# A change to a kernel

A Trainium2 kernel in raw Bass. Each change is traced through the code before it is run; then its result is given, and at the end why.

## The inputs

From the reference program:

~~~python
kernel_name = 'mk_gnn_resnorm_d2_gnn_r8_118ed0'
~~~

The reference program's inputs, by name, type and shape:

~~~text
x: float32 [6250, 256]
src: int32 [106250]
dst: int32 [106250]
edge_weight: float32 [106250]
edge_weight_n2: float32 [106250]
L0_gnn_gamma: float32 [256]
L0_gnn_beta: float32 [256]
L0_gnn_W_in: float32 [256, 256]
L0_gnn_b_in: float32 [256]
L0_gnn_W_out: float32 [256, 256]
L0_gnn_b_out: float32 [256]
L0_gnn_W_x2i: float32 [512, 512]
L0_gnn_b_x2i: float32 [512]
L0_gnn_W_h2h: float32 [256, 512]
L1_gnn_weight: float32 [256, 256]
L1_gnn_bias: float32 [256]
~~~

## The kernel

This version passes the check below. Parts that the changes do not touch are left out, as marked.

~~~python
import concourse.bass as bass
import concourse.mybir as mybir
from contextlib import ExitStack
P = 128
N, D, E = 6250, 256, 106250
NT = -(-N // P)
NTP = NT + 1
FULL = N // P
TAIL = N - FULL * P
CPG = 4
GE = CPG * P
NG = -(-(E // GE + NT) // 8) * 8
# ... lines 13 to 24 left out
FIRST = 20
GATES = 3
RING = 4
LAST_ROWS = 8
LAST_HOTS = 6
LAST_SUMS = 4
PARTS = E // GE + NT
GATHERED = NG_PLAIN
FREED = GATHERED - LAST_ROWS
UNIT_BITS = 9
FIRST_END = E // GE
EPS = 1e-5
F32 = mybir.dt.float32
BF16 = mybir.dt.bfloat16
I32 = mybir.dt.int32
ALU = mybir.AluOpType
ACT = mybir.ActivationFunctionType
AX = mybir.AxisListType
class Chain:
    def __init__(self, engine, semaphore, base=0):
        self.engine, self.semaphore, self.base, self.n = engine, semaphore, base, 0
    def __call__(self, instruction):
        instruction.then_inc(self.semaphore, 1)
        self.n += 1
        self.engine.wait_ge(self.semaphore, self.base + self.n)
def need(engine, semaphore, value):
    if not isinstance(value, int) or value > 0:
        engine.wait_ge(semaphore, value)
def is_tile(t):
    return not isinstance(t, int) or 0 <= t < NT
def over_tiles(engine, step, after=0, lag=1, turn=2):
    peeled = -(-lag // turn)
    for t in range(turn * peeled):
        step(t, t % turn)
    with engine.Fori(peeled, FULL // turn) as i:
        for s in range(turn):
            step(turn * i + s, s)
    for t in range(FULL, FULL + 1 + after):
        step(t, t % turn)
def gnn_program(nc, x, src, dst, edge_weight, edge_weight_n2, gamma, beta, w_in, b_in, w_out, b_out,
                w_x2i, b_x2i, w_h2h, w_l1, b_l1, out):
    ctx = ExitStack()
    with ctx:
        def sb(name, shape, dt=F32):
            return ctx.enter_context(nc.sbuf_tensor(name, shape, dt))
        def dram(name, shape, dt=F32):
            return nc.dram_tensor(name, shape, dt, kind="Internal").ap()
        class Semaphores(dict):
            def __missing__(self, name):
                self[name] = ctx.enter_context(nc.semaphore(name))
                return self[name]
        S = Semaphores()
        const_rows = dram("const_rows", [2, 2 * D])
        x1_table = dram("x1_table", [NT * P, D])
        group_row = dram("group_row", [NG], I32)
# ... lines 80 to 85 stand in the diff
        COLUMNS_W = 4 * D + 7 * NC
        arena = sb("arena", [P, COLUMNS_W + X_AT + 4160])
        columns, work = arena[:, 0:COLUMNS_W], arena[:, COLUMNS_W:COLUMNS_W + X_AT + 4160]
        def area(at, shape, dt=F32):
            n = 1
            for d in shape:
                n *= d
            v = work[:, at:at + n]
            if len(shape) == 2:
                v = v.rearrange("p (a b) -> p a b", b=shape[1])
            elif len(shape) == 3:
                v = v.rearrange("p (a b c) -> p a b c", b=shape[1], c=shape[2])
            return v if dt == F32 else v.bitcast(dt)
        flat_c = node_c[:, :, :].rearrange("p t d -> p (t d)")
        def part_c(k, n=1):
            return flat_c[:, k * NC:(k + n) * NC]
        win, mask, scan, rank, half_win, half_unit, upper_half, win_b = (part_c(k) for k in range(8))
        mask_i, scan_i = mask.bitcast(I32), scan.bitcast(I32)
        win_m, scan_m, rank_m, half_win_m, upper_m = (v[:, 0:NM] for v in (win, scan, rank, half_win, upper_half))
        mask_im, scan_im = mask_i[:, 0:NM], scan_i[:, 0:NM]
        kept, rest_cnt = sb("kept", [P, NX]), sb("rest_cnt", [P, NTP // 2])
        rest_code = kept[:, :]
        rec = part_c(8, 4).rearrange("p (c k) -> p c k", k=4)
        reload = part_c(8, 4).rearrange("p (h q k) -> p h q k", h=2, k=4)
        rec_put = sb("rec_put", [P, RING, 4])
        wio = columns[:, 0:4 * D].rearrange("p (k n) -> p k n", k=2)
        slot_f, src_f, place = (columns[:, 4 * D + k * NC:4 * D + (k + 1) * NC] for k in range(3))
        slot, src_id = slot_f.bitcast(I32), src_f.bitcast(I32)
        raw_si, raw_di = area(0, [NC], I32), area(NC, [NC], I32)
        raw_place = slot_f
        raw = [area(2 * NC, [NC]), half_unit, area(X_AT - 2 * NC, [NC]), area(X_AT - NC, [NC])]
        carried = columns[:, 4 * D + 3 * NC:4 * D + 7 * NC].rearrange("p (c k) -> p c k", k=RW)
        BACK_W = 2 * CPG * PARTS
        back = columns[:, 0:BACK_W].rearrange("p (c k) -> p c k", k=2)
        wx = sb("wx", [P, 4, 2 * D])
        wh = sb("wh", [P, 2, 2 * D])
        back_id = wh[:, :, :].rearrange("p k n -> p (k n)").bitcast(I32)[:, 0:2 * NU]
        w1 = sb("w1", [P, 2, D])
        gamma_b, beta_b, b1_b = sb("gamma_b", [P, D]), sb("beta_b", [P, D]), sb("b1_b", [P, D])
        place_lines = w1[:, :, :].rearrange("p k d -> p (k d)").bitcast(BF16)
        ident_lines = b1_b[:, 0:P // 2].bitcast(BF16)
        bias_b = sb("bias_b", [P, 4 * D])
        bio_b, bx_b = bias_b[:, 0:2 * D], bias_b[:, 2 * D:4 * D]
        mean_b, scale_b = sb("mean_b", [P, D]), sb("scale_b", [P, D])
        eps_c = sb("eps_c", [P, 1])
        dev = sb("dev", [P, 2])
        ident, ones, upper = sb("ident", [P, P]), sb("ones", [P, P]), sb("upper", [P, P])
        iota = sb("iota", [P, P])
        iota_w = sb("iota_w", [P, NTP])
        iota_u = flat_c[:, 12 * NC:12 * NC + NU]
# ... lines 136 to 143 left out
        free_row = tile_tabs[0:1, 0:FREED].bitcast(I32)
        basew, diag = sb("basew", [P, NTP]), sb("diag", [P, NTP])
        endcol = sb("endcol", [P, 1])
        unit_id = row_of(10, 0)
        endcol_g = sb("endcol_g", [P, 1])
        part_wins = sb("part_wins", [1, PARTS // 4], I32)
        two_dests = sb("two_dests", [1, NU // 2], I32)
        dlow, dhigh = sb("dlow", [P, 2]), sb("dhigh", [P, 2])
        dlowi, dwini = sb("dlowi", [P, 2], I32), sb("dwini", [P, 2], I32)
        wide, widest = sb("wide", [P, 2]), sb("widest", [P, 1])
        flag = sb("flag", [1, 1], I32)
        low_tab = sb("low_tab", [1, NG], I32)
        low_two = sb("low_two", [1, NG // 2], I32)
        four_wins = sb("four_wins", [1, NU // 4], I32)
        wins_f = part_c(11)[0:1, 0:NU // 4]
        parts_f = part_c(11)[0:1, 2 * P:2 * P + PARTS // 4]
        pair_row = sb("pair_row", [1, NU // 2], I32)
        zeros = sb("zeros", [P, 1, MW])
        stage = sb("stage", [P, RING, CPG], I32)
        bn6, mv, rstd = sb("bn6", [P, 2, 6]), sb("mv", [P, 4, 2]), sb("rstd", [P, 4, 1])
        mv_all, rstd_all = kept[:, 0:2 * NT].rearrange("p (t k) -> p t k", k=2), kept[:, 2 * NT:3 * NT]
        big = area(0, [RING, CPG, MW])
        hot_at = RING * CPG * MW
        hot = area(hot_at, [2, CPG, P])
        hot_b = [area(hot_at + 1024 + k * GE, [CPG, P]) for k in range(2)] + [v.rearrange("p (a b) -> p a b", b=P) for v in (bio_b, bx_b)]
        hot_w = area(hot_at + 1024, [2, CPG, P])
        hot_ahead = area(hot_at + 4928, [GE])
        tab = area(hot_at + 2048, [RING, D])
        extra = hot_at + 3584
        cx, cg, ct = (area(extra + a, [n]) for a, n in ((0, D), (D, 3 * D), (4 * D, D)))
        pair = area(hot_at + 2048, [RING, 4, MW])
        gates_in = columns[:, 8 * D:8 * D + GATES * 4 * D].rearrange("p (k n) -> p k n", k=GATES)
        ub, gb = area(2048, [2, 2 * D]), area(3072, [2, 2 * D])
        st = area(hot_at, [2, 4, P])
        node_rows = area(hot_at + 2048, [2, D])
        result = wx[:, :, :].rearrange("p k (u d) -> p (k u) d", d=D)
        xn, hn = area(hot_at + 1024, [2, D]), area(hot_at + 1536, [2, D])
        shifted = area(hot_at + 1024, [2, 2 * D])
        mean_t = area(hot_at + 2048, [2, P])
        turned = area(hot_at + 1024, [4, 2, P])
        last_hot = [hot[:, k, :, :] for k in range(2)] + [area(hot_at + 2304 + k * GE, [CPG, P]) for k in range(LAST_HOTS - 2)]
        last_rows = arena[:, BACK_W:BACK_W + LAST_ROWS * CPG * D].rearrange("p (k c) -> p k c", k=LAST_ROWS)
        assert LAST_ROWS & LAST_ROWS - 1 == 0 and BACK_W <= 4 * D + NC and BACK_W + LAST_ROWS * CPG * D <= COLUMNS_W + 2048
        assert PARTS % (4 * RING) == 0 and PARTS <= NG
        slot_row = low_tab[0:1, 0:PARTS]
        parts_i, parts_n = (area(hot_at + 4928 + k * PARTS, [PARTS])[0:1, :] for k in range(2))
        xs, xt = area(X_AT, [RING, 2 * D]), area(X_AT + 3904, [D])
        shift_t, bio_t, w_t = area(X_AT + 2048, [2, P]), area(X_AT + 2304, [4, P]), area(X_AT + 2880, [8, P])
        const_row = xs[0:1, 2:4, :]
        in_sums = node_a[:, :, :].rearrange("p t d -> p (t d)").rearrange("p (k n) -> p k n", k=2)
# ... lines 194 to 199 stand in the diff
            return hot[:, h, :, :].rearrange("p a b -> p (a b)")
        def halves(v):
            return v.rearrange("p (k n) -> p k n", k=2)
        def bank(name, n=1):
            return ctx.enter_context(nc.psum_tensor(name, [P, n * 2 * D], F32))
        banks23, banks67 = bank("ps23", 2), bank("ps67", 2)
        ps = [bank("ps0"), bank("ps1")] + [banks23[:, k * 2 * D:(k + 1) * 2 * D] for k in range(2)] + [bank("ps4"), bank("ps5")]
        ps += [banks67[:, k * 2 * D:(k + 1) * 2 * D] for k in range(2)]
        unit, picked = banks23[:, 0:NM], banks67[:, 0:NM]
        numbers_in, numbers_out = banks67[:, NM:NM + P], ps[6][:, D + P:2 * D]
        def tile_of(table, t, d=D):
            return table[:, bass.ds(t, 1), 0:d].rearrange("p o d -> p (o d)")
        def row_view(v):
            return v.rearrange("(o n) -> o n", o=1)
        edges = ((src, raw_si, "ends_loaded"), (dst, raw_di, "ends_loaded"),
                 (edge_weight, raw[2], "weight_loaded"), (edge_weight_n2, raw[3], "weight_loaded"))
        PLAIN, ALL = NG_PLAIN // RING, NG // RING
        PAIRS = NU // 2
        def pairs_of(g):
            done = [(n * PAIRS + RING * (PLAIN - FIRST) - 1) // (RING * (PLAIN - FIRST)) for n in (g - RING * FIRST, g + 1 - RING * FIRST)]
            return list(range(max(done[0], 0), min(done[1], PAIRS)))
        PACKED = NTP // 2
        LOW_BITS, WIN_BITS = 13, 6
        RANKED = 14
# ... lines 224 to 229 stand in the diff
        SUMMED = FULL // (2 * RING)
        SQUARED = SUMMED + 1 + FULL // 4
        SHIFTS = SQUARED + 5
        XPAIRS = FULL // 2
        X_SHIFT = 1 + XPAIRS // RING
        PREP = RANKED
        BATCHES = -(-NT // RING)
        TURN_LAG, WEIGH_LAG, FINAL_LAG = 2, 3, 4
        def final_sum(t):
            return ps[6 + t % 2][:, 0:D]
        def whole_by(t):
            return FIRST_END + t
        def finals_of(g, lag):
            return [t for t in range(NT) if min(whole_by(t) + lag, LAST) == g]
        def batch(b):
            return range(b * RING, min((b + 1) * RING, NT))
        message_units = messages.rearrange("(n p j) c -> n p (j c)", p=P, j=UR // P)
        def units_of(engine, q):
            v = engine.value_load(pair_row[0:1, bass.ds(q, 1)]).with_bounds(min_val=0, max_val=(NU - NT) * (1 + (1 << UNIT_BITS)))
            return [(v & ((1 << UNIT_BITS) - 1)).with_bounds(min_val=0, max_val=NU - NT),
                    (v >> UNIT_BITS).with_bounds(min_val=0, max_val=NU - NT)]
        def scales_of(g):
            return [b for b in range(BATCHES) if batch(b)[-1] in finals_of(g - 1, FINAL_LAG)]
        block = ctx.enter_context(nc.Block())
        @block.sync
        def _(sp):
            sp.wait_ge(S["pads_set"], 1)
            full2 = (E - P * GE) // GE
            even = full2 // 16 * 16
            for a, to, loaded in edges:
                v = to.rearrange("p (h q) -> p h q", h=2)
                rows = a[0:(P + full2) * GE].rearrange("(g q) -> g q", q=GE)
                sp.dma_start(v[:, 0, :], rows[0:P, :]).then_inc(S[loaded], 16)
                sp.dma_start(v[0:even, 1, :], rows[P:P + even, :]).then_inc(S[loaded], 16)
            sp.wait_ge(S["flagged"], 1)
            general = nc.sync.value_load(flag[0:1, 0:1], min_val=0, max_val=1)
            with sp.If(general):
                sp.wait_ge(S["re_empty"], 1)
                for g in range(NG // 16):
                    sp.dma_start(records[g * 16 * GE:(g + 1) * 16 * GE, :].rearrange("(p q) k -> p (q k)", p=P),
                                 rec[:, 0:16 * GE // P, :].rearrange("p q k -> p (q k)")).then_inc(S["re_cleared"], 16)
                sp.wait_ge(S["re_put"], 16 * NC)
                rv = records.rearrange("(h g q) k -> h g (q k)", h=2, q=GE)
                for hh in range(2):
                    sp.dma_start(reload[:, hh, :, :].rearrange("p q k -> p (q k)"), rv[hh]).then_inc(S["re_loaded"], 16)
            sp.wait_ge(S["lows"], 1)
            sp.dma_start(group_row.rearrange("(h g) -> g h", h=2), dlowi[:, :],
                         allow_slow_non_contiguous=True).then_inc(S["low_tabs"], 16)
            sp.wait_ge(S["low_tabs"], 16)
            sp.dma_start(low_tab[:, :], row_view(group_row)).then_inc(S["low_tabs"], 16)
            sp.wait_ge(S["low_tabs"], 32)
            def x_load(q, s):
                sp.dma_start(xs[:, s, :].rearrange("p (t d) -> p t d", t=2),
                             x[2 * q * P:(2 * q + 2) * P, :].rearrange("(t p) d -> p t d", p=P)).then_inc(S[f"xs_loaded{s}"], 16)
            sp.dma_start(xt[0:TAIL, :], x[FULL * P:N, :]).then_inc(S["xt_loaded"], 16)
            for q in range(XPAIRS):
                need(sp, S["x_used"], q - RING + 1)
                x_load(q, q % RING)
            for q in range(XPAIRS):
                need(sp, S["x_used"], XPAIRS - RING + q + 1 if q < RING else 0)
                need(sp, S["x_sq_used"], q - RING + 1)
                x_load(q, q % RING)
            sp.wait_ge(S["const_made"], 1)
            sp.dma_start(const_rows.rearrange("(o k) n -> o (k n)", o=1), const_row.rearrange("p k n -> p (k n)")).then_inc(S["const_moved"], 16)
            sp.wait_ge(S["const_moved"], 16)
            def out_loads(g, s):
                need(sp, S["out_mm"], g - RING + 1)
                r = nc.sync.value_load(low_tab[0:1, bass.ds(g, 1)]).with_bounds(min_val=0, max_val=N - P)
                sp.dma_start(tab[:, s, :], x[bass.ds(r, P), :]).then_inc(S[f"out_load{s}"], 16)
            def out_turn(i, first=False):
                for s in range(RING):
                    out_loads(RING * i + s, s)
                    if first and s == 1:
                        sp.wait_ge(S["prep_mm"], 4)
                        sp.dma_start(cx, x[0:P, :]).then_inc(S["cx_loaded"], 16)
                        sp.wait_ge(S["slots_ready"], 1)
                        sp.dma_start(in_w_row.rearrange("p (k d) -> p k d", d=D),
                                     zeros[0:1, :, 0:D].broadcast_to([1, NTP * P // D, D])).then_inc(S["row_cleared"], 16)
                    if s == (3 if first else 2) and is_tile(i):
                        sp.wait_ge(S["c_h"], i + 1)
                        sp.wait_ge(S["c_turned"], i + 1)
                        if isinstance(i, int) and i + 1 == FULL:
                            sp.dma_start(cx[0:TAIL, :], x[FULL * P:N, :]).then_inc(S["cx_loaded"], 16)
                        elif is_tile(i + 1):
                            sp.dma_start(cx, x[bass.ds((i + 1) * P, P), :]).then_inc(S["cx_loaded"], 16)
                    if s == 3 and is_tile(i):
                        sp.wait_ge(S["c_sum"], i + 1)
                        sp.dma_start(gate_rows[bass.ds(i * P, P), :], cg).then_inc(S["c_stored"], 16)
            out_turn(0, first=True)
            for i in range(1, FULL - 1):
                out_turn(i)
            for i in range(FULL - 1, PLAIN):
                out_turn(i)
            with sp.If(general):
# ... lines 324 to 329 stand in the diff
                for k in range(RING):
                    sp.wait_ge(S[f"sent{k}"], 16 * CPG * ALL)
            def back_load(q, k):
                need(sp, S["back_mm"], 2 * (q - RING + 1))
                need(sp, S["back_kept"], 2 * (q - RING + 1))
                units = units_of(nc.sync, q)
                for u in range(2):
                    sp.dma_start(pair[:, k, 2 * u:2 * u + 2, :].rearrange("p j c -> p (j c)"),
# ... lines 338 to 343 stand in the diff
            def gates_load(t, s):
                need(sp, S["gate_sums"], t - GATES + 1)
                need(sp, S["xn_made"], t - GATES + 1)
                sp.dma_start(gates_in[:, s, 0:3 * D], gate_rows[bass.ds(t * P, P), :]).then_inc(S[f"gates_load{s}"], 16)
                if isinstance(t, int) and t == FULL:
                    sp.dma_start(gates_in[0:TAIL, s, 3 * D:4 * D], x[FULL * P:N, :]).then_inc(S[f"gates_load{s}"], 16)
                else:
                    sp.dma_start(gates_in[:, s, 3 * D:4 * D], x[bass.ds(t * P, P), :]).then_inc(S[f"gates_load{s}"], 16)
            sp.wait_ge(S["w_turned"], 1)
            sp.dma_start(w1[:, :, :], w_l1.rearrange("(k p) n -> p k n", p=P)).then_inc(S["weights"], 16)
            sp.dma_start(b1_b[:, :], row_view(b_l1).broadcast_to([P, D])).then_inc(S["weights"], 16)
            sp.wait_ge(S["c_stored"], 16 * NT)
            sp.wait_ge(S["sums_done"], 1)
            sp.dma_start(const_b.rearrange("p k n -> p (k n)"),
                         const_rows.rearrange("(o k) n -> o (k n)", o=1).broadcast_to([P, 4 * D])).then_inc(S["const_moved"], 16)
            def x1_store(k, n=SPAN):
                sp.wait_ge(S["x1_made"], k * SPAN + n)
                sp.dma_start(x1_table[bass.ds(k * (SPAN * P), n * P), :].rearrange("(t p) d -> p t d", p=P),
                             node_c[:, bass.ds(k * SPAN, n), 0:D]).then_inc(S["x1_stored"], 16)
            for t in range(3 * SPAN):
                gates_load(t, t % GATES)
            with sp.Fori(3, SPANS) as i:
                for s in range(SPAN):
                    gates_load(SPAN * i + s, s % GATES)
                    if s == SPAN - 1:
                        x1_store(i - 3)
            gates_load(FULL, 0)
            for k in range(SPANS - 3, SPANS - 1):
                x1_store(k)
            x1_store(SPANS - 1, SPAN + 1)
            for g in range(GATHERED):
                sp.wait_ge(S[f"second_rows{g % LAST_ROWS}"], (g // LAST_ROWS + 1) * 16 * CPG)
                sp.sem_inc(S["second_landed"], 1)
                if 0 <= g - 3 < FREED:
                    done = nc.sync.value_load(free_row[0:1, g - 3:g - 2], min_val=1, max_val=LAST)
                    sp.wait_ge(S["second_mm"], done)
                    sp.sem_inc(S["second_freed"], 1)
            sp.wait_ge(S["result_stored0"], 16 * (BATCHES // 2 + 2))
            sp.wait_ge(S["result_stored1"], 16 * (BATCHES // 2))
        @block.gpsimd
        def _(pool):
            link = Chain(pool, S["constants"])
            nc.gpsimd.memset(ones[:, :], 1.0)
            link(nc.gpsimd.memset(ident[:, :], 0.0))
            link(nc.gpsimd.affine_select(out=ident[:, :], in_=ident[:, :], compare_op=ALU.not_equal, fill=1.0,
                                         base=0, pattern=[[-1, P]], channel_multiplier=1))
            link(nc.gpsimd.affine_select(out=upper[:, :], in_=ones[:, :], compare_op=ALU.is_gt, fill=0.0,
                                         base=0, pattern=[[1, P]], channel_multiplier=-1))
            nc.gpsimd.memset(zeros[:, :, :], 0.0)
            nc.gpsimd.memset(eps_c[:, :], EPS)
# ... lines 394 to 422 left out
            for g in range(RING * FIRST):
                if g >= RING:
                    pool.wait_ge(S["in_mm"], g - RING + 1)
# ... lines 426 to 440 left out
            for g in range(RING * FIRST, NG_PLAIN):
                if g < RING * (FIRST + 1):
                    pool.wait_ge(S[f"sent{g % RING}"], 16 * CPG * PLAIN)
                else:
                    pool.wait_ge(S["in_mm"], g - RING + 1)
# ... lines 446 to 480 left out
        def _(act):
# ... lines 482 to 495 left out
            for d, s in ((wio[:, :, 0:D], w_in.rearrange("(k p) n -> p k n", p=P)),
# ... lines 497 to 499 left out
                         (gamma_b[:, :], row_view(gamma).broadcast_to([P, D])),
                         (beta_b[:, :], row_view(beta).broadcast_to([P, D])),
                         (bio_b[:, 0:D], row_view(b_in).broadcast_to([P, D])),
                         (bio_b[:, D:2 * D], row_view(b_out).broadcast_to([P, D])),
                         (bx_b, row_view(b_x2i).broadcast_to([P, 2 * D]))):
# ... lines 505 to 528 left out
            nc.scalar.activation(ident_lines, ident[:, :], ACT.Copy)
# ... lines 530 to 560 left out
            for i in range(PREP + 5, FIRST - 1):
                scale_turn(i)
            for s in range(RING - 1):
                in_scale(FIRST - 1, s)
# ... lines 565 to 582 left out
            in_scale(FIRST - 1, RING - 1)
# ... lines 584 to 606 left out
            act.wait_ge(S["w_turned"], 1)
# ... lines 608 to 611 left out
            for g in range(RING * FIRST, NG_PLAIN):
# ... lines 613 to 704 left out
        def _(pe):
            pe.wait_ge(S["constants"], 5)
            pe.wait_ge(S["widest"], 1)
            nc.tensor.matmul(ps[6][:, 0:1], ones[:, :], widest[:, :], start=True, stop=True).then_inc(S["widest"], 1)
            def place_sums(ready, done):
                pe.wait_ge(ready, 1)
                nc.tensor.matmul(ps[6][:, 0:NTP], upper[:, :], cnt[:, :], start=True, stop=True)
                nc.tensor.matmul(ps[6][:, P:P + NTP], ones[:, :], cnt[:, :], start=True, stop=True).then_inc(done, 1)
# ... lines 713 to 717 left out
            with pe.If(general):
                for n in range(8):
                    if n:
                        pe.wait_ge(S["re_copied"], n)
                    for j in range(CPG):
                        last = nc.tensor.transpose(ps[6][:, j * P:(j + 1) * P], by_chunk(raw[n // 2])[:, n % 2, j, :], ident[:, :])
# ... lines 724 to 726 left out
                for j in range(CPG):
                    last = nc.tensor.transpose(ps[6][:, j * P:(j + 1) * P], by_chunk(raw[0])[:, 1, j, :], ident[:, :])
                last.then_inc(S["re_turned"], 1)
            pe.wait_ge(S["edges_final"], 1)
            def turn(to, v, half, turned):
                for j in range(CPG):
                    last = nc.tensor.transpose(to[:, j * P:(j + 1) * P], by_chunk(v)[:, half, j, :], ident[:, :])
# ... lines 734 to 743 left out
            def in_mm(i, s):
# ... lines 745 to 747 left out
                need(pe, S["in_added"], g - 1)
# ... lines 749 to 752 left out
                last.then_inc(S["in_mm"], 1)
            def in_turn(i, after=None):
                for s in range(RING):
                    in_mm(i, s)
                    if after:
                        after(i, s)
            def x_sum(i, s):
                pe.wait_ge(S[f"xs_loaded{s}"], 16 * i)
                nc.tensor.matmul(ps[0][:, :], ones[:, :], xs[:, s, :], start=isinstance(i, int) and i == 1 and s == 0, stop=False).then_inc(S["x_used"], 1)
            def x_square_sum(i, s):
                pe.wait_ge(S["x_sq"], RING * (i - X_SHIFT) + s - 1)
                nc.tensor.matmul(ps[1][:, :], ones[:, :], xs[:, (s - 2) % RING, :], start=isinstance(i, int) and i == X_SHIFT and s == 2,
# ... lines 765 to 768 left out
            def last_square_sums(i, s):
                if s < 2:
                    x_square_sum(i, s)
                elif s == 2:
                    pe.wait_ge(S["x_sq"], XPAIRS + 1)
                    nc.tensor.matmul(ps[1][:, 0:D], ones[0:TAIL, :], xs[0:TAIL, 0, 0:D], start=False, stop=True).then_inc(S["x_sq_used"], 1)
# ... lines 775 to 779 left out
            nc.tensor.matmul(ps[0][:, 0:D], ones[0:TAIL, :], xt[0:TAIL, :], start=False, stop=True).then_inc(S["x_sum"], 1)
            in_turn(X_SHIFT, first_square_sums)
            def tile_sums():
                pe.wait_ge(S["counted"], 2)
                nc.tensor.matmul(ps[6][0:1, 0:NU], ones[0:NT, 0:1], mask[0:NT, 0:NU], start=True, stop=True)
                nc.tensor.matmul(ps[2][0:1, 0:FREED], ones[0:NT, 0:1], mask[0:NT, NU:NU + FREED], start=True, stop=True)
                nc.tensor.matmul(ps[3][0:1, 0:PARTS], ones[0:NT, 0:1], scan[0:NT, 0:PARTS], start=True, stop=True).then_inc(S["place_sums"], 1)
# ... lines 787 to 793 left out
            def turn_affine():
                pe.wait_ge(S["x_var"], 3)
                for k in range(2):
                    nc.tensor.transpose(ps[0][:, k * P:(k + 1) * P], scale_b[:, k * P:(k + 1) * P], ident[:, :])
                for k in range(2):
                    last = nc.tensor.transpose(ps[0][:, (2 + k) * P:(3 + k) * P], mean_b[:, k * P:(k + 1) * P], ident[:, :])
                last.then_inc(S["affine_turned"], 1)
            def shift_products():
# ... lines 802 to 806 left out
                for to, c in ((ps[3], 0), (ps[0], D)):
                    for k in range(2):
                        for m in range(2):
                            last = nc.tensor.transpose(to[:, (2 * k + m) * P:(2 * k + m + 1) * P],
                                                       wio[:, k, c + m * P:c + (m + 1) * P], ident[:, :])
                last.then_inc(S["prep_mm"], 1)
            def turn_biases():
                pe.wait_ge(S["biases"], 1)
                for k in range(4):
                    last = nc.tensor.transpose(ps[1][:, k * P:(k + 1) * P], bio_b[:, k * P:(k + 1) * P], ident[:, :])
# ... lines 817 to 832 left out
            for i in range(RANKED, FIRST - 1):
# ... lines 834 to 851 left out
            def out_turn(i, tiles, first=False):
                for s in range(RING):
                    g, h = RING * i + s, s % 2
                    if not (first and s < 2):
                        out_mm(g, h)
                    if s % 2:
                        pe.wait_ge(S["w_hot"], g + 1)
                        pe.wait_ge(S["out_carried"], g + 1)
                        need(pe, S["w_added"], g - 1)
                        if s == 1 and tiles:
                            pe.wait_ge(S["c_out"], i + 1)
                        for k in range(2):
                            for j in range(CPG):
                                last = nc.tensor.matmul(ps[4][0:1, k * P:(k + 1) * P], big[:, s - 1 + k, j, D + 1:D + 2], hot_w[:, k, j, :],
                                                        start=j == 0, stop=j == CPG - 1)
                            last.then_inc(S["w_mm"], 1)
                    if s == 0 and tiles:
                        pe.wait_ge(S["cx_loaded"], (i + 1) * 16)
                        need(pe, S["c_out"], i)
                        need(pe, S["w_added"], g)
                        for k in range(2):
                            last = nc.tensor.transpose(ps[4][:, (2 + k) * P:(3 + k) * P], cx[:, k * P:(k + 1) * P], ident[:, :])
                        last.then_inc(S["c_turned"], 1)
                    if s == 1 and tiles:
                        pe.wait_ge(S["c_out"], i + 1)
                        need(pe, S["c_sum"], i)
                        for k in range(2):
                            last = nc.tensor.matmul(ps[7][:, :], ct[:, k * P:(k + 1) * P], wh[:, k, :], start=k == 0, stop=k == 1)
                        last.then_inc(S["c_mm"], 1)
                    if g + 2 < NG_PLAIN:
                        spread_places(g + 2, ps[5])
                    elif NG_PLAIN <= g < NG - 1:
                        spread_places(g + 1, ps[5])
            pe.wait_ge(S["weights_copied"], 5)
            pe.wait_ge(S["base_chain"], 3 * PACKED + 1)
            spread_places(0, ps[6])
            in_mm(FIRST - 1, 0)
            out_mm(0, 0, hot_ahead)
            spread_places(1, ps[6])
            in_mm(FIRST - 1, 1)
            in_mm(FIRST - 1, 2)
            out_mm(1, 1, hot_flat(0))
            in_mm(FIRST - 1, RING - 1)
            pe.wait_ge(S["in_added"], RING * FIRST)
            out_turn(0, True, first=True)
            for i in range(1, NT):
                out_turn(i, True)
            for i in range(NT, PLAIN):
                out_turn(i, False)
            with pe.If(general):
                spread_places(NG_PLAIN, ps[5])
                for i in range(PLAIN, ALL):
# ... lines 904 to 912 stand in the diff
                    need(pe, S["back_added"], 2 * q + u - 3)
                    for j in range(2):
                        last = nc.tensor.matmul(ps[2 * (k % 2) + u][:, 0:SUMS], hot_b[k][:, 2 * u + j, :],
                                                pair[:, k, 2 * u + j, 0:SUMS], start=j == 0, stop=j == 1)
# ... lines 917 to 925 stand in the diff
            with pe.If(general):
                with pe.Fori(PLAIN, ALL) as i:
                    in_turn(i)
            def gates_step(t, s):
                if is_tile(t):
                    pe.wait_ge(S["e_rows"], t + 1)
                    need(pe, S["e_out"], t - 1)
                    for k in range(2):
                        last = nc.tensor.transpose(ps[s % 2][:, k * P:(k + 1) * P], node_rows[:, s % 2, k * P:(k + 1) * P], ident[:, :])
                    last.then_inc(S["e_turned"], 1)
                if is_tile(t - 1):
                    r, b = 1 - s % 2, 2 + (s - 1) % 3
                    pe.wait_ge(S["e_out"], t)
                    need(pe, S["gate_sums"], t - 3)
                    for k in range(4):
                        last = nc.tensor.matmul(ps[b][:, :], st[:, r, k, :], wx[:, k, :], start=k == 0, stop=k == 3)
                    last.then_inc(S["e_mm"], 1)
            over_tiles(pe, gates_step, 1, turn=SPAN)
            def x1_sums(i, s):
                pe.wait_ge(S["x1_made"], NT)
                t = 2 * (RING * i + s)
                nc.tensor.matmul(ps[6][:, :], ones[:, :], node_c[:, t:t + 2, 0:D], start=t == 0, stop=False)
            def last_x1_sum():
                nc.tensor.matmul(ps[6][:, 0:D], ones[0:TAIL, :], node_c[0:TAIL, FULL, 0:D], start=False, stop=True).then_inc(S["x1_sum"], 1)
            def pair_sum(k, s, first=False):
                pe.wait_ge(S["x1_sq"], k + 1)
                nc.tensor.matmul(ps[7][:, :], ones[:, :], shifted[:, s, :], start=first, stop=False).then_inc(S["x1_sq_used"], 1)
            def last_pair_sum(k, s):
                pe.wait_ge(S["x1_sq"], k + 1)
                nc.tensor.matmul(ps[7][:, 0:D], ones[0:TAIL, :], shifted[0:TAIL, s, 0:D], start=False, stop=True).then_inc(S["x1_sq_used"], 1)
            def second_turn(i, after=None):
                for s in range(RING):
                    g = RING * i + s
                    h = g % LAST_HOTS
                    pe.wait_ge(S["second_hot"], g + 1)
                    rows = nc.tensor.value_load(slot_row[0:1, g:g + 1], min_val=1, max_val=GATHERED)
                    k = (rows & (LAST_ROWS - 1)).with_bounds(min_val=0, max_val=LAST_ROWS - 1)
                    pe.wait_ge(S["second_landed"], rows)
                    need(pe, S["second_added"], g - LAST_SUMS + 1)
                    for j in range(CPG):
                        last = nc.tensor.matmul(ps[g % LAST_SUMS][:, 0:D], last_hot[h][:, j, :],
                                                last_rows[:, bass.ds(k, 1), j * D:(j + 1) * D].rearrange("p o d -> p (o d)"),
                                                start=j == 0, stop=j == CPG - 1)
                    last.then_inc(S["second_mm"], 1)
                    if after:
                        after(i, s)
            for i in range(SUMMED):
                second_turn(i, x1_sums)
            last_x1_sum()
            second_turn(SUMMED)
            def pairs(i, s):
# ... lines 977 to 986 left out
            for k in range(2):
                nc.tensor.transpose(ps[6][:, k * P:(k + 1) * P], mean_b[:, k * P:(k + 1) * P], ident[:, :])
                last = nc.tensor.transpose(ps[7][:, k * P:(k + 1) * P], scale_b[:, k * P:(k + 1) * P], ident[:, :])
# ... lines 990 to 995 left out
            def turn_final(t):
# ... lines 997 to 999 left out
                for k in range(2):
                    last = nc.tensor.transpose(ps[4 + t % 2][:, k * P:(k + 1) * P], node_a[:, t, k * P:(k + 1) * P], ident[:, :])
# ... lines 1002 to 1025 left out
        def _(dve):
# ... lines 1027 to 1225 left out
            def hot_in(g, s, numbers):
                need(dve, S["in_mm"], g - 1)
# ... lines 1228 to 1234 left out
            def add_in(g, s, low):
                dve.wait_ge(S["in_mm"], g + 1)
                need(dve, S["in_added"], g)
                o = in_sums[:, :, bass.ds(low, P)]
                V.tensor_tensor(o, o, halves(ps[4 + s % 2][:, 0:D]), ALU.add).then_inc(S["in_added"], 1)
# ... lines 1240 to 1330 left out
            def tile_ends():
                link(V.tensor_tensor(diag[:, :], ends[:, :], ident[:, 0:NTP], ALU.mult))
# ... lines 1333 to 1389 left out
            for i in range(RANKED, FIRST - 1):
# ... lines 1391 to 1406 left out
            def add_weights(i, s):
# ... lines 1408 to 1410 left out
                for k in range(2):
                    need(dve, S["w_added"], g + k)
                    o = in_w_row[:, bass.ds(lows[k], P)]
# ... lines 1414 to 1448 left out
            def last_in_turn():
                left = [step for k in range((FIRST - 1 - RANKED) * BASES_T, PACKED) for step in base_steps(k)]
                assert not left
                g = RING * (FIRST - 1)
                hot_in(g, 0, numbers_in)
                lows = two_lows(FIRST - 2, 2)
# ... lines 1455 to 1459 left out
                lows = two_lows(FIRST - 1, 0)
# ... lines 1461 to 1464 left out
                lows = two_lows(FIRST - 1, 2)
                add_in(g + 2, 2, lows[0])
                out_hots(0, 1, iota[:, :], hot_flat(0))
            assert PREP + 5 == FIRST - 1
            last_in_turn()
            in_end(FIRST)
            dve.wait_ge(S["in_added"], RING * FIRST)
# ... lines 1472 to 1506 left out
            dve.sem_inc(S["w_summed"], 1)
# ... lines 1508 to 1515 left out
            def hot_back(q, k):
                dve.wait_ge(S["back_rel"], q + 1)
                need(dve, S["back_mm"], 2 * (q - RING + 1))
                V.tensor_tensor(hot_b[k], iota_ps[:, :].rearrange("p (o n) -> p o n", o=1).broadcast_to([P, CPG, P]),
                                pair[:, k, :, D + 2:D + 3].broadcast_to([P, CPG, P]), ALU.is_equal).then_inc(S["back_hot"], 1)
            def windows(n, of, table=four_wins):
                v = V.value_load(table[0:1, bass.ds(n, 1)]).with_bounds(min_val=0, max_val=1 << (4 * WIN_BITS))
                return [((v >> (WIN_BITS * u)) & ((1 << WIN_BITS) - 1)).with_bounds(min_val=0, max_val=NT) for u in of]
            def add_back(q, k, u, w):
                dve.wait_ge(S["back_mm"], 2 * q + u + 1)
                need(dve, S["back_added"], 2 * q + u)
                o = tile_of(node_c, w, SUMS)
                V.tensor_tensor(o, o, ps[2 * (k % 2) + u][:, 0:SUMS], ALU.add).then_inc(S["back_added"], 1)
            def both(g):
                before, now, after = (pairs_of(n) for n in (g - 1, g, g + 1))
                ahead = g == RING * FIRST
                if len(now) > 1 and not ahead:
                    rel_pair(now[1])
                for n in range(2):
                    if n < len(before):
                        add_pair(before[n])
                    if n == 0 and len(now) > 1 and not ahead:
                        hot_pair(now[1])
                if g % 2 == 0:
                    in_lows[:] = two_lows(g // RING, g % RING)
                add_in(g, g % RING, in_lows[g % 2])
                if after:
                    rel_pair(after[0])
                if g + 1 < NG_PLAIN:
                    hot_in(g + 1, (g + 1) % RING, iota_ps)
                if after:
                    hot_pair(after[0])
            four, in_lows = [], []
            def add_pair(q):
                if q % 2 == 0:
                    four[:] = windows(q // 2, range(4))
                for u in range(2):
                    add_back(q, q % RING, u, four[2 * (q % 2) + u])
            def hot_pair(q):
                hot_back(q, q % RING)
            tiles_i = bio_b[0:1, 0:NU].bitcast(I32)
            for u in range(4):
                last = V.tensor_scalar(tiles_i.rearrange("p (n u) -> p n u", u=4)[:, :, u], four_wins[:, :], WIN_BITS * u,
                                       (1 << WIN_BITS) - 1, ALU.logical_shift_right, ALU.bitwise_and)
            link(last)
            link(V.tensor_copy(bx_b[0:1, 0:NU], tiles_i))
            link(V.tensor_scalar(bx_b[0:1, 0:NU], bx_b[0:1, 0:NU], float(P), None, ALU.mult))
            dve.sem_inc(S["w_summed"], 1)
            hot_in(RING * FIRST, 0, iota_ps)
            dve.wait_ge(S["w_turned"], 1)
# ... lines 1566 to 1576 stand in the diff
            with dve.If(general):
                in_start(PLAIN)
                in_turn(PLAIN, first=True, numbers=iota_ps)
                with dve.Fori(PLAIN + 1, ALL - 1) as i:
                    in_turn(i, numbers=iota_ps)
                in_turn(ALL - 1, last=True, numbers=iota_ps)
                in_end(ALL)
                dve.wait_ge(S["in_added"], NG)
            dve.wait_ge(S["in_added"], NG_PLAIN)
            dve.wait_ge(S["back_added"], NU)
            dve.sem_inc(S["sums_done"], 1)
            dve.wait_ge(S["back_kept"], 2 * PAIRS)
            tiles_of = parts_i.bitcast(I32)
            for u in range(4):
                last = V.tensor_scalar(tiles_of.rearrange("p (n u) -> p n u", u=4)[:, :, u], part_wins[:, :], WIN_BITS * u,
                                       (1 << WIN_BITS) - 1, ALU.logical_shift_right, ALU.bitwise_and)
            link(last)
            link(V.tensor_copy(parts_n, tiles_of))
            for k in range(PARTS // P):
                c = slice(k * P, (k + 1) * P)
                last = V.scalar_tensor_tensor(parts_n[:, c], iota[0:1, :], float(k * P + 1), parts_n[:, c], ALU.add, ALU.subtract)
            link(last)
            link(V.tensor_copy(slot_row, parts_n))
            dve.wait_ge(S["const_moved"], 32)
            def stats(y, t, s):
                dve.wait_ge(S["e_y"], t + 1)
                need(dve, S["e_mv"], t - 1)
                dve.sem_inc(S["may"], 1)
                V.bn_stats(bn6[:, s, :], y).then_inc(S["e_bn"], 1)
            def mean_var(t, s):
                dve.wait_ge(S["e_bn"], t + 1)
                need(dve, S["mv_kept"], t - 1)
                dve.sem_inc(S["may"], 1)
                V.bn_aggr(mv[:, s, :], bn6[:, s, :]).then_inc(S["e_mv"], 1)
            def gates_step(t, s):
                r = 1 - s
                if is_tile(t - 1):
                    chain = Chain(dve, S["u_chain"], 2 * (t - 1))
                    dve.wait_ge(S["e_mm"], t)
                    need(dve, S["gates_made"], t - 2)
                    dve.sem_inc(S["may"], 1)
                    u = ps[2 + ((now[0][1] if now[0] else t) - 1) % 3][:, :]
                    chain(V.scalar_tensor_tensor(u, const_b[:, 0, :], in_w[:, bass.ds(t - 1, 1)], u, ALU.mult, ALU.add))
                    chain(V.scalar_tensor_tensor(u, const_b[:, 1, :], node_c[:, bass.ds(t - 1, 1), D], u, ALU.mult, ALU.add))
                    b = (now[0][1] - 1 if now[0] else t - 1) % GATES
                    dve.wait_ge(S[f"gates_load{b}"], gates_loads(t))
                    V.tensor_tensor(ub[:, r, :], u, gates_in[:, b, 0:2 * D], ALU.add).then_inc(S["gate_sums"], 1)
                if is_tile(t - 4):
                    stats(tile_of(node_c, t - 4), t - 4, s)
                if is_tile(t - 5):
# ... lines 1627 to 1844 left out
~~~

## The check

Each version is built for the chip and then run in the instruction-level simulator with its race detector on. The run must end, and the outputs must be finite and agree with the reference within bounds. A version can fail by a data race, a semaphore race, a deadlock, NaN or inf, wrong values, a read of memory that it has not written, or a refusal by the build. The simulator fills memory that was never written with NaN and refuses most reads of bytes that still belong to an earlier tile.

## Change 1, to the kernel above

~~~diff
--- before.py
+++ after.py
@@ -80,6 +80,7 @@
         records = dram("records", [NG * GE, 4])
         messages = dram("messages", [MROWS, MW])
         gate_rows = dram("gate_rows", [NT * P, 3 * D])
+        weight_row = dram("weight_row", [NT * P])
         node_a = sb("node_a", [P, NTP, D])
         node_c = sb("node_c", [P, NTP, MW])
         X_AT = RING * CPG * MW + 2 * NC
@@ -194,6 +195,7 @@
         low_tiles = NTP // 2
         in_w_row = flat_c[0:1, low_tiles * MW:low_tiles * MW + NTP * P]
         in_w = sb("in_w", [P, NT])
+        weight_tiles = upper[0:NT, :]
         neg_mean = in_w
         const_b = area(0, [2, 2 * D])
         def hot_flat(h):
@@ -224,6 +226,7 @@
         CLEARED = 2 * NTP // 5
         BASES_T = 5
         LAST = PARTS
+        WEIGHTS_AT = RING * (FIRST + 3)
         LAST_TURNS = LAST // RING
         LOADS_W = 9 * 16
         STATS = FULL // 2 + 1
@@ -324,6 +327,8 @@
                 with sp.Fori(PLAIN, ALL) as i:
                     for s in range(RING):
                         out_loads(RING * i + s, s)
+            sp.wait_ge(S["w_summed"], 1)
+            sp.dma_start(row_view(weight_row), in_w_row[:, 0:NT * P]).then_inc(S["row_kept"], 16)
             for k in range(RING):
                 sp.wait_ge(S[f"sent{k}"], 16 * CPG * PLAIN)
             with sp.If(general):
@@ -338,6 +343,8 @@
                                  message_units[bass.ds(units[u], 1), :, :].rearrange("o p c -> p (o c)")).then_inc(S[f"back_load{k}"], 16)
             for k in range(RING):
                 back_load(k, k)
+            sp.wait_ge(S["row_kept"], 16)
+            sp.dma_start(weight_tiles, weight_row.rearrange("(t p) -> t p", p=P)).then_inc(S["row_back"], 16)
             for i in range(1, PAIRS // RING):
                 for k in range(RING):
                     back_load(RING * i + k, k)
@@ -904,9 +911,6 @@
                     out_turn(i, False)
             pe.wait_ge(S["w_summed"], 2)
             nc.tensor.matmul(ps[6][:, 0:NU], ones[0:1, :], bx_b[0:1, 0:NU], start=True, stop=True).then_inc(S["w_turned"], 1)
-            for t in range(NT):
-                last = nc.tensor.matmul(ps[4][:, t:t + 1], in_w_row[:, t * P:(t + 1) * P], ones[0:1, 0:1], start=True, stop=True)
-            last.then_inc(S["w_turned"], 1)
             def back_mm(q, k):
                 pe.wait_ge(S["back_hot"], q + 1)
                 for u in range(2):
@@ -917,9 +921,12 @@
                     last.then_inc(S["back_mm"], 1)
             for q in pairs_of(RING * FIRST):
                 back_mm(q, q % RING)
-            pe.wait_ge(S["w_summed"], 3)
             in_mm(FIRST, 0)
             for g in range(RING * FIRST + 1, NG_PLAIN):
+                if g == WEIGHTS_AT:
+                    pe.wait_ge(S["row_back"], 16)
+                    pe.wait_ge(S["in_added"], g - 1)
+                    nc.tensor.transpose(ps[4][:, D:D + NT], weight_tiles, ident[0:NT, 0:NT]).then_inc(S["w_turned"], 1)
                 in_mm(g // RING, g % RING)
                 for q in pairs_of(g):
                     back_mm(q, q % RING)
@@ -1566,11 +1573,13 @@
             for q in pairs_of(RING * FIRST):
                 rel_pair(q)
                 hot_pair(q)
-            dve.wait_ge(S["w_turned"], 2)
-            V.tensor_copy(in_w[:, :], ps[4][:, 0:NT]).then_inc(S["w_summed"], 1)
+            dve.wait_ge(S["row_kept"], 16)
             V.memset(node_c[:, low_tiles:NTP, :], 0.0).then_inc(S["sums_zeroed"], 1)
             dve.wait_ge(S["sums_zeroed"], n + 1)
             for g in range(RING * FIRST, NG_PLAIN):
+                if g == WEIGHTS_AT:
+                    dve.wait_ge(S["in_mm"], g + 1)
+                    link(V.tensor_copy(in_w[:, :], ps[4][:, D:D + NT]))
                 both(g)
             for q in pairs_of(NG_PLAIN - 1):
                 add_pair(q)
~~~

### Trace

1. The diff in order.
- New DRAM row `weight_row`, `[NT * P]` = 6272 fp32.
- `weight_tiles = upper[0:NT, :]`, a second name for 49 partitions of `upper`.
- `WEIGHTS_AT = RING * (FIRST + 3)` = 92.
- SP: waits `w_summed` ≥ 1, stores `in_w_row[:, 0:NT * P]`, increments `row_kept`.
- SP, after the first four `back_load` calls: waits `row_kept`, loads `weight_tiles`, increments `row_back`.
- PE: 49 one-column matmuls into `ps[4]` and their `w_turned` increment are gone.
- PE: `pe.wait_ge(S["w_summed"], 3)` is gone; one transpose into `ps[4][:, D:D + NT]` is added at g = 92.
- DVE: the `w_turned` ≥ 2 wait and the early copy into `in_w` are gone; a `row_kept` wait replaces them, and a linked copy stands before `both(92)`.

2. Sizes. N = 6250 gives NT = 49, NTP = 50, FULL = 48. `in_w_row` has NTP * P = 6400 columns, so 0:6272 is inside it. The "row_cleared" DMA zeroes 25 × 256 = 6400 columns, so padding nodes 6250 to 6271 hold written zeros. `row_view(weight_row)` is `[1, 6272]`, equal to the source. The reload is `[49, 128]` on both sides, with 512-byte runs. The DMA moves SBUF to DRAM and back, fp32 to fp32, and does not touch PSUM. The new allocation is in DRAM, so no SBUF sum is needed.

3. Does the store read a finished row? It waits for `w_summed` ≥ 1, the first `dve.sem_inc(S["w_summed"], 1)`. The old PE reader waited for 2. The first increment comes after lines 1472 to 1506, which are left out and should hold the `add_weights` turns. Between the first and second increment, the printed lines write `bio_b` and `bx_b` only; lines 1508 to 1515 are left out. A bare `sem_inc` is not a completion signal for the last add unless a wait or an explicit drain stands in front of it, and whether one does is in the omitted lines. No printed line shows an `add_weights` turn after the first increment. This remains a residual risk.

4. Is the row overwritten before it is saved? `in_w_row` lies in `node_c` from tile 25, and DVE clears it with `V.memset(node_c[:, low_tiles:NTP, :], 0.0)`. In front stands `dve.wait_ge(S["row_kept"], 16)`. The Trainium skill on DMA engines says that the full 16 means all data landed, so the source has been read. `row_kept` has one DMA, so no other increment can fill it. Earlier PE readers of that region are covered by `dve.wait_ge(S["w_turned"], 1)`, since PE matmuls complete in program order and only the removed matmuls stood after that increment. Closed.

5. DRAM write then read. SP executes `sp.wait_ge(S["row_kept"], 16)` before the reload. Queue order would not suffice; the semaphore does. Closed.

6. Is `upper` free? Pool writes it in the constants chain and PE reads it in `place_sums`. PE waits `constants` ≥ 5 first. The reload follows `w_summed` ≥ 1, which follows the outgoing phase that DVE drains from PE. `place_sums` feeds the slot and place numbers used long before. No printed line reads `upper` after the reload. The regions left out could hold another reader; none is visible.

7. Can the new SP wait deadlock? SP has issued all out loads, the `cx` loads, the gate stores and the general loop before `w_summed` ≥ 1. DVE reaches its first increment from outgoing matmuls fed by those loads. It needs `pair` only later, in `rel_pair` and `hot_pair`. SP then waits `sent`, issues `back_load(0..3)` with no positive `back_mm` requirement, and issues the reload before any `back_load` that needs `back_mm`. DVE's `row_kept` wait needs only the store. No cycle.

8. First trip without the `w_summed` ≥ 3 wait. It protected the DVE read of `ps[4][:, 0:NT]` from `in_mm(FIRST, 0)`, which writes `ps[4]`. That read is gone. Older DVE reads of weight sums in `ps[4][0:1, ...]` belong before `w_summed` 2, for which PE still waits. The `c_out` reads end by count 49, awaited in turn 48. Closed on printed lines.

9. The transpose at g = 92. PE has issued `in_mm(91)` into `ps[5]`; `ps[4]` was last filled at g = 90. `pe.wait_ge(S["in_added"], g - 1)` asks for 91, so adds 0 through 90 are complete. DVE may be in add 91, which reads `ps[5]`, and in pair sums in banks 0 to 3. Bank 4 has no printed reader then. `iota_ps` is defined out of sight, so its bank is not seen here; `w_turned` 1 announces the numbers in `ps[6][:, 0:NU]`, not in bank 4.
Shapes: input `[49, 128]`, identity `[49, 49]`, output `[128, 49]` fp32 at columns 256 to 304, inside the 512-column bank. It gives `in_w[p, t] = row[t * P + p]`, the same values as the removed matmuls. `ident` is still used by later transposes, so it is intact.

10. Flags in bank 4. No accumulation is open there: in_mm(90) is complete and in_mm(92) starts after the transpose. The Trainium skill on PSUM says that `first_mm` clears bits, not data, so in_mm(92) starting its group on columns 0:256 leaves columns 256:305 readable. Closed.

11. The DVE read. It waits `in_mm` ≥ 93, the increment of in_mm(92), issued after the transpose. The Trainium skill on the tensor engine says that matmuls start and complete in program order, so the transpose is complete. PE's next write to bank 4 is in_mm(94), with `need(pe, S["in_added"], g - 1)` = 93, hence after `add_in(92)`, which DVE issues after the linked copy. in_mm(93) uses `ps[5]`; `back_mm` uses banks 0 to 3. No bank conflict.

12. Can the turn at 92 deadlock? in_mm(92) needs `hot_in(92)`, issued inside `both(91)`, ahead of DVE's new wait. PE's 91 count is met by `both(90)`. Pair sums that `both(91)` needs come from `pairs_of(90)`, already issued by PE. `row_back` is met by step 7. From g = 93 to the last trip the loop is unchanged.

13. Counters. `w_turned` reaches 2 with printed waiters only at 1. `w_summed` ends at 2, and the printed wait for 3 is removed together with its increment. The extra `link` raises its own `self.n`, so its later waits shift with it; an absolute waiter on that chain from another engine is not printed. `in_w` is read by DVE in `gates_step`, after the copy. `neg_mean` shares those bytes; its uses are left out, and before this change too in_w was live until the gates.

14. Weighing. The riskiest new access is the DMA read of `in_w_row` after only `w_summed` ≥ 1; the later overwrite is closed by `dve.wait_ge(S["row_kept"], 16)`, while completion of the last add rests on omitted lines. If that failed, it would be a data race; a hidden reader of `upper` would come next. The bank-4 access is closed by the `in_added` ≥ 91 and `in_mm` ≥ 93 waits. The forecast is a pass.

Verdict before the run: it passes the check (chance of passing: 77 in 100).

### Result

The version passed the check. It also gave the right result on a Trainium2 chip.

## Why change 1 passed

A near version failed with a data race:

~~~text
PsumBankConflict: PSUM bank conflict (core 0): DVE READ(ps4) and the earlier PE WRITE(ps4) both use PSUM bank 6, partitions 0-31, and nothing orders them: the earlier instruction is PE instruction #3030 and engine DVE is only synchronized with PE instructions through #3022.
Prior Instruction I-37214 :  PE Matmult out=[dt.float32@ps4_set+128:[[512, 128], [1, 128]]] in=[dt.float32@arena_set+12736:[[18560, 128], [1, 128]], dt.float32@arena_set+9100:[[18560, 128], [1, 128]]] start_tensor_calc=False stop_tensor_calc=True tile_size=(128, 128) tile_position=(0, 0)  update:S[in_mm]++1
[cut]
~~~

From that version to this one:

~~~diff
--- before.py
+++ after.py
@@ -1579,5 +1579,5 @@
             for g in range(RING * FIRST, NG_PLAIN):
                 if g == WEIGHTS_AT:
-                    dve.wait_ge(S["w_turned"], 2)
+                    dve.wait_ge(S["in_mm"], g + 1)
                     link(V.tensor_copy(in_w[:, :], ps[4][:, D:D + NT]))
                 both(g)
~~~

The place most easily broken is the bank of `ps[4]` at g = 92. The message numbers it PSUM bank 6; the trace's bank numbers are indices into `ps`. PE transposes the weights into `ps[4][:, D:D + NT]` (columns 256 to 304). It then runs `in_mm(92)` into columns 0 to 255 of the same bank without waiting for the DVE copy. Disjoint columns do not help: the PSUM page says that PE and DVE accesses to one bank and quadrant must be kept apart.

Here DVE first executes `dve.wait_ge(S["in_mm"], g + 1)`, that is 93. `in_mm(92)` carries that increment and follows the transpose, so both are complete. `in_mm(93)` uses `ps[5]`. `in_mm(94)` returns to `ps[4]`, but `need(pe, S["in_added"], g - 1)` makes it wait for 93, which `add_in(92)` supplies after the linked copy.

The near version waited for `w_turned` ≥ 2, which is only the transpose. The message names a DVE read of ps4 against PE #3030, a matmul with `update:S[in_mm]++1`. DVE was synchronized only through #3022. The gap of 8 fits the transpose followed by the 4 × 2 matmuls of `in_mm(92)`. That those are the instructions is likely, since the loop body of `in_mm` is not fully printed. The rule comes from the skill page and the message; the order comes from the code.

The trace in hindsight. The forecast was right. Step 11 decided it: the wait for 93 covers `in_mm(92)`, and the 93 required by `in_mm(94)` covers the copy. Step 3 left the last weight add before `w_summed` 1 to omitted lines, and step 6 left a later reader of `upper` to them. Steps 8 and 13 also leaned on unseen waits. The pass shows that the simulator's race detector found nothing at these places in its run, and the chip's result was right. The unseen lines themselves remain unread.

To carry over. When a result is parked in unused columns of a PSUM bank that PE keeps writing, check that PE's next write to that bank waits for the reader, or that the reader waits for that write and the following one waits for the reader. A wait for the producing transpose alone is too early where PE's next write to the bank does not wait for the reader.
